# A change to a kernel

A Trainium2 kernel in Tile for eight cores. Each change is traced through the code before it is run; then its result is given, and at the end why.

## The reference

~~~python
import numpy as np
import jax
import jax.numpy as jnp
def _softmax(x, axis=-1):
    return jax.nn.softmax(x, axis=axis)
def _gelu(x):
    return jax.nn.gelu(x, approximate=True)
def _silu(x):
    return jax.nn.silu(x)
def _sigmoid(x):
    return jax.nn.sigmoid(x)
def _layernorm(x, axis=-1, eps=1e-05):
    m = jnp.mean(x, axis=axis, keepdims=True)
    v = jnp.var(x, axis=axis, keepdims=True)
    return (x - m) / jnp.sqrt(v + eps)
def _scatter_add(tgt, idx, src, axis=0):
    return tgt.at[idx].add(src)
def _segment_sum(src, seg, n):
    return jax.ops.segment_sum(src, seg, n)
kernel_name = 'mk_macaron_d1_jaxref_r8_5de910'
def setup_float32(seed: int=0):
    np.random.seed(seed)
    _w = jnp.asarray
    def _L0_attn_setup():
        import jax, jax.numpy as jnp
        import numpy as np
        BATCH, SEQ, D_MODEL, STATE_DIM = (8, 256, 128, 128)
        def _cayley_circulant_eigenvalues(a_params, n):
            half_n = n // 2
            a_full = jnp.zeros((n,), dtype=a_params.dtype)
            a_full = a_full.at[1:half_n].set(a_params[:half_n - 1])
            a_full = a_full.at[half_n + 1:].set(-a_params[:half_n - 1][::-1])
            omega = jnp.fft.fft(a_full).imag
            w2 = omega * omega
            denom = 1.0 + w2
            return ((1.0 - w2) / denom + 1j * (-2.0 * omega / denom)).astype(jnp.complex64)
        key = jax.random.key(0)
        k1, k2, k3, k4 = jax.random.split(key, 4)
        u = jax.random.normal(k1, (BATCH, SEQ, D_MODEL), dtype=jnp.float32)
        a_params = jax.random.normal(k2, (STATE_DIM // 2,), dtype=jnp.float32) * 0.1
        B_w = jax.random.normal(k3, (STATE_DIM, D_MODEL), dtype=jnp.float32) / np.sqrt(D_MODEL).astype(np.float32)
        C_w = jax.random.normal(k4, (D_MODEL, STATE_DIM), dtype=jnp.float32) / np.sqrt(STATE_DIM).astype(np.float32)
        D = jnp.zeros((D_MODEL,), dtype=jnp.float32)
        return {'u': u, 'a_params': a_params, 'B_w': B_w, 'C_w': C_w, 'D': D}
    _L0_attn_in = _L0_attn_setup()
    def _L0_ffn_setup():
        import jax, jax.numpy as jnp
        import numpy as np
        B, S, D = (4, 256, 128)
        E = 8
        F = 512
        T = B * S
        CAP = 160
        key = jax.random.key(0)
        k1, k2, k3, k4 = jax.random.split(key, 4)
        inputs = jax.random.normal(k1, (B, S, D), dtype=jnp.float32)
        gate_w = jax.random.normal(k2, (D, E), dtype=jnp.float32) / np.sqrt(D)
        w1 = jax.random.normal(k3, (E, D, F), dtype=jnp.float32) / np.sqrt(D)
        w2 = jax.random.normal(k4, (E, F, D), dtype=jnp.float32) / np.sqrt(F)
        return {'inputs': inputs, 'gate_w': gate_w, 'w1': w1, 'w2': w2}
    _L0_ffn_in = _L0_ffn_setup()
    _d = {'L0_attn_u': _L0_attn_in['u'], 'L0_attn_a_params': _L0_attn_in['a_params'], 'L0_attn_B_w': _L0_attn_in['B_w'], 'L0_attn_C_w': _L0_attn_in['C_w'], 'L0_attn_D': _L0_attn_in['D'], 'L0_ffn_gate_w': _L0_ffn_in['gate_w'], 'L0_ffn_w1': _L0_ffn_in['w1'], 'L0_ffn_w2': _L0_ffn_in['w2']}
    _x0 = _d['L0_attn_u']
    _d['L0_attn_u'] = jax.random.normal(jax.random.fold_in(jax.random.key(0), 1), (8, 512, 128), dtype=_x0.dtype)
    del _x0
    return _d
def reference_float32(L0_attn_u, L0_attn_a_params, L0_attn_B_w, L0_attn_C_w, L0_attn_D, L0_ffn_gate_w, L0_ffn_w1, L0_ffn_w2):
    def _L0_attn_ref(u, a_params, B_w, C_w, D):
        import jax, jax.numpy as jnp
        import numpy as np
        BATCH, SEQ, D_MODEL, STATE_DIM = (8, 256, 128, 128)
        def _cayley_circulant_eigenvalues(a_params, n):
            half_n = n // 2
            a_full = jnp.zeros((n,), dtype=a_params.dtype)
            a_full = a_full.at[1:half_n].set(a_params[:half_n - 1])
            a_full = a_full.at[half_n + 1:].set(-a_params[:half_n - 1][::-1])
            omega = jnp.fft.fft(a_full).imag
            w2 = omega * omega
            denom = 1.0 + w2
            return ((1.0 - w2) / denom + 1j * (-2.0 * omega / denom)).astype(jnp.complex64)
        n = B_w.shape[0]
        lambdas = _cayley_circulant_eigenvalues(a_params, n)
        Bu = jnp.einsum('bsd,nd->bsn', u, B_w)
        def step(h, bu_t):
            Wh = jnp.fft.ifft(lambdas * jnp.fft.fft(h.astype(jnp.float32))).real.astype(h.dtype)
            h_new = Wh + bu_t
            return (h_new, h_new)
        h0 = jnp.zeros((u.shape[0], n), dtype=u.dtype)
        _, hs = jax.lax.scan(step, h0, jnp.swapaxes(Bu, 0, 1))
        y = jnp.einsum('sbn,dn->bsd', hs, C_w) + D * u
        return y
    def _L0_ffn_ref(inputs, gate_w, w1, w2):
        import jax, jax.numpy as jnp
        import numpy as np
        B, S, D = (4, 256, 128)
        E = 8
        F = 512
        T = B * S
        CAP = 160
        tokens = inputs.reshape(-1, D)
        logits = tokens @ gate_w
        probs = jax.nn.softmax(logits, axis=-1)
        expert_idx = jnp.argmax(probs, axis=-1)
        mask1 = jax.nn.one_hot(expert_idx, E, dtype=tokens.dtype)
        pos = (jnp.cumsum(mask1, axis=0) - 1.0).astype(jnp.int32)
        sec_mask = mask1[:, :, None] * jax.nn.one_hot(pos, CAP, dtype=tokens.dtype)
        combine_weights = probs[:, :, None] * sec_mask
        expert_input = jnp.einsum('tec,td->ecd', sec_mask, tokens)
        h = jax.nn.relu(jnp.einsum('ecd,edf->ecf', expert_input, w1))
        expert_output = jnp.einsum('ecf,efd->ecd', h, w2)
        out = jnp.einsum('tec,ecd->td', combine_weights, expert_output)
        return out.reshape(inputs.shape)
    x = L0_attn_u
    x = x + 0.5 * _L0_ffn_ref(_layernorm(x, axis=-1), L0_ffn_gate_w, L0_ffn_w1, L0_ffn_w2)
    x = x + _L0_attn_ref(_layernorm(x, axis=-1), L0_attn_a_params, L0_attn_B_w, L0_attn_C_w, L0_attn_D)
    x = x + 0.5 * _L0_ffn_ref(_layernorm(x, axis=-1), L0_ffn_gate_w, L0_ffn_w1, L0_ffn_w2)
    return x
_drawn_inputs = setup_float32
def setup_float32(seed=0):
    import zlib
    import numpy as np
    out = dict(_drawn_inputs(seed))
    spreads = {'L0_attn_D': (0.0, 0.8)}
    factors = {}
    for name, (base, spread) in spreads.items():
        noise = np.random.default_rng([zlib.crc32(name.encode()), seed]).standard_normal(out[name].shape)
        drawn = base * np.exp(spread * noise) if base else spread * noise
        out[name] = jnp.asarray(drawn.astype(out[name].dtype))
    for name, factor in factors.items():
        out[name] = (out[name] * factor).astype(out[name].dtype)
    return out
def setup_inputs():
    return {k: jnp.asarray(v).astype(jnp.bfloat16) for k, v in setup_float32(0).items()}
def reference(**inputs):
    out = reference_float32(**{k: v.astype(jnp.float32) for k, v in inputs.items()})
    return jax.tree.map(lambda v: v.astype(jnp.bfloat16), out)
~~~

## The kernel

This version passes the check below. Parts that the changes do not touch are left out, as marked.

~~~python
from contextlib import ExitStack
import ml_dtypes
import numpy as np
import concourse.bass as bass
from concourse import mybir
BF = mybir.dt.bfloat16
F32 = mybir.dt.float32
F16 = mybir.dt.float16
ALU = mybir.AluOpType
AF = mybir.ActivationFunctionType
AX = mybir.AxisListType
CAP = 160
NE = 8
STEP = CAP + 1
def input_shard_spec():
    m = ("core_a", "core_b", "hbm")
    return {
        "L0_attn_u": (m, None, None),
        "L0_ffn_w1": (m, None, None),
        "L0_ffn_w2": (m, None, None),
    }
def _consts():
    i = np.arange(128)
    ident = np.eye(128)
    cen = np.eye(128) - 1.0 / 128
    tri = (i[:, None] <= i[None, :]).astype(np.float64)
    a2 = tri - 1.0
    a2m = a2 + 8192.0 * ident
    identm = -float(STEP) * ident
    slot = np.repeat(np.arange(1, CAP + 1), 2)[None, :].repeat(128, 0)
    swap = np.zeros((128, 128))
    for j in range(64):
        swap[j + 64, j] = -1.0
        swap[j, j + 64] = 1.0
    bf = np.concatenate([ident, cen, a2m, slot, a2, tri, identm, swap], 1).astype(ml_dtypes.bfloat16)
    n = i[:, None]
    k = np.arange(64)[None, :]
    ang = 2 * np.pi * ((n * k) % 128) / 128
    qre = np.cos(ang)
    qim = -np.sin(ang)
    qim[:, 0] = 1.0 - 2.0 * (i % 2)
    q1 = np.concatenate([qre, qim], 1)
    q2 = np.concatenate([qim, -qre], 1)
    pre = 2.0 / 128 * np.cos(ang)
    pre[:, 0] = 1.0 / 128
    pim = -2.0 / 128 * np.sin(ang)
    pim[:, 0] = (1.0 - 2.0 * (i % 2)) / 128
    p1 = np.concatenate([pre, pim], 1)
    p2 = np.concatenate([pim, -pre], 1)
    ssin = np.zeros((128, 128))
    nn = np.arange(1, 64)[:, None]
    s = -2.0 * np.sin(2 * np.pi * ((nn * k) % 128) / 128)
    ssin[0:63, :] = np.concatenate([s, s], 1)
    gs = np.zeros((128, 10))
    for e in range(8):
        gs[:, e] = -STEP * (8 - e) + i + 1
    for g in range(2):
        gs[:, 8 + g] = -STEP * (8 - i // 16) + 129 + 16 * g + i % 16
    w8 = np.tile(8.0 - np.arange(8), 4)[None, :].repeat(128, 0)
    fa = np.concatenate([ssin, gs, w8], 1).astype(np.float32)
    fq = np.concatenate([q1, q2, p1, p2], 1).astype(np.float32)
    pt = np.zeros((8, 128, 16), np.float32)
    for r in range(8):
        pt[r, :, 0] = 8 - r
        pt[r, :, 8:16] = (np.arange(8) < r).astype(np.float32)[None, :]
    return bf, fa, fq, pt
class K:
    pass
class Bank:
    def __init__(self):
        self.tile = None
        self.left = 0
        self.first = True
    def f32(self):
        return self.tile[:]
    def bf(self):
        return self.tile[:].bitcast(BF)
class Plan:
    HOP = 0.18
    SAME = {"V": 0.13, "A": 0.14, "G": 0.1, "P": 0.0, "S": 0.0}
    def __init__(self, avail):
        self.ops = []
        self.avail = dict(avail)
        self.writers, self.readers = {}, {}
    def op(self, eng, dur, fn, r=(), w=(), acc=(), lat=0.0):
        o = K()
        o.eng, o.fn, o.lat = eng, fn, lat
        o.dur = dur if isinstance(dur, dict) else {e: dur for e in eng}
        o.i = len(self.ops)
        o.deps, o.at = set(), 0.0
        for t in tuple(r):
            assert t in self.writers or t in self.avail, t
            o.deps |= set(self.writers.get(t, ()))
            o.at = max(o.at, self.avail.get(t, 0.0))
        for t in w:
            o.deps |= set(self.writers.get(t, ())) | set(self.readers.get(t, ()))
        for t in r:
            self.readers.setdefault(t, []).append(o.i)
        for t in w:
            self.writers.setdefault(t, []).append(o.i)
        for t in acc:
            self.writers.setdefault(t, []).append(o.i)
        o.banks = [t for t in {*r, *w, *acc} if isinstance(t, Bank)]
        for b in o.banks:
            b.left += 1
        self.ops.append(o)
    def run(self, t0, tiles, filler):
        ops = self.ops
        n = len(ops)
        succ = [[] for _ in ops]
        for o in ops:
            for d in o.deps:
                succ[d].append(o.i)
        rank = [0.0] * n
        for o in reversed(ops):
            tail = max((rank[k] for k in succ[o.i]), default=0.0)
            rank[o.i] = min(o.dur.values()) + o.lat + self.HOP + tail
        free = {e: t0 for e in "VAGPS"}
        banks = [(t0, t) for t in tiles]
        done = {}
        where = {}
        todo = set(range(n))
        waiting = {o.i: len(o.deps) for o in ops}
        ready = {i for i in todo if not waiting[i]}
        last_pe = t0
        while todo:
            best = None
            for i in ready:
                o = ops[i]
                fresh = [b for b in o.banks if b.tile is None]
                if len(fresh) > len(banks):
                    continue
                at = o.at
                if fresh:
                    at = max(at, sorted(t for t, _ in banks)[len(fresh) - 1] + self.HOP)
                for e in o.eng:
                    t = max(free[e], at)
                    for d in o.deps:
                        t = max(t, done[d] + (self.SAME[e] if where[d] == e and not ops[d].lat else self.HOP))
                    key = (t - 0.06 * 0, -rank[i], o.dur[e])
                    fin = t + o.dur[e]
                    if len(o.eng) > 1:
                        key = (t, -rank[i], fin)
                    if best is None or key < best[0]:
                        best = (key, i, e, t)
            assert best is not None, "out of banks"
            _, i, e, t = best
            o = ops[i]
            for b in o.banks:
                if b.tile is None:
                    banks.sort(key=lambda q: q[0])
                    b.tile = banks.pop(0)[1]
            if e == "P":
                filler(t - last_pe)
                last_pe = t + o.dur[e]
            o.fn(e)
            free[e] = t + o.dur[e]
            done[i] = t + o.dur[e] + o.lat
            where[i] = e
            for b in o.banks:
                b.left -= 1
                if not b.left:
                    banks.append((done[i], b.tile))
            todo.discard(i)
            ready.discard(i)
            for k in succ[i]:
                waiting[k] -= 1
                if not waiting[k]:
                    ready.add(k)
def kernel(tc, ins, outs):
    nc = tc.nc
    V, A, G, PE = nc.vector, nc.scalar, nc.gpsimd, nc.tensor
    bfc, fac, fqc, pt = _consts()
    d_bf = nc.inline_tensor(bfc, name="c_bf")
    d_fa = nc.inline_tensor(fac, name="c_fa")
    d_fq = nc.inline_tensor(fqc, name="c_fq")
    d_pt = nc.inline_tensor(pt, name="c_pt")
    out = outs[0]
    with ExitStack() as es:
        pool = es.enter_context(tc.sbuf_pool(name="sb", bufs=1))
        pp = es.enter_context(tc.psum_pool(name="ps", bufs=1))
        def T(shape, dt, name):
            return pool.tile(shape, dt, name=name)
        bank_tiles = [pp.tile([128, 512], F32, name=f"bank{k}") for k in range(8)]
        pfill = bank_tiles.pop()
        B = {}
        for s in (0, 1):
            B["m", s] = T([128, 8, 4], BF, f"mall{s}")
            B["c", s] = T([128, 8, 8], BF, f"call{s}")
            B["ya", s] = T([128, 8, 128], BF, f"ya{s}")
            B["yb", s] = T([128, 2, 128], BF, f"yb{s}")
        B["x", 0] = T([128, 8, 512], BF, "xall0")
        for c in range(4):
            B["x", 1, c] = T([128, 8, 128], BF, f"xall1{c}")
        fin = T([128, 8, 512], BF, "fin")
        cc = es.enter_context(
            tc.collective(
                replica_groups=[list(range(8))],
                shared_outs=[t[:] for t in B.values()] + [fin[:]],
                sems=11,
            )
        )
        es.enter_context(tc.manual_schedule())
        x0 = T([128, 4, 128], BF, "x0")
        cb = T([128, bfc.shape[1]], BF, "cb")
        fa = T([128, fac.shape[1]], F32, "fa")
        gate = T([128, 8], BF, "gate")
        ap_ = T([64, 1], BF, "ap_")
        ptt = T([128, 16], F32, "ptt")
        NB = 384 + 2 * CAP
        nc.sync.dma_start(out=x0[:], in_=ins["L0_attn_u"][0, :, :].rearrange("(c p) f -> p c f", c=4))
        nc.scalar.dma_start(out=cb[:, 0:256], in_=d_bf[:, 0:256])
        nc.scalar.dma_start(out=gate[:], in_=ins["L0_ffn_gate_w"][:, :])
        nc.scalar.dma_start(out=fa[:], in_=d_fa[:, :])
        nc.scalar.dma_start(out=ap_[:], in_=ins["L0_attn_a_params"][:].rearrange("(p a) -> p a", a=1))
        A.preload_act_table_set("natural_log_exp_and_others")
        nc.sync.dma_start(out=cb[:, 256:NB], in_=d_bf[:, 256:NB])
        pid = nc.sync.partition_id()
        nc.sync.dma_start(out=ptt[:].unsqueeze(1), in_=d_pt[bass.ds(pid, 1), :, :].rearrange("a p f -> p a f"))
        w1r = T([128, 512], BF, "w1r")
        w2 = T([128, 4, 128], BF, "w2")
        bw = T([128, 128], BF, "bw")
        cw = T([128, 128], BF, "cw")
        dv = T([128, 1], BF, "dv")
        fq = T([128, 512], F32, "fq")
        ident, cen, a2m = (cb[:, 128 * q:128 * q + 128] for q in range(3))
        slot = cb[:, 384:NB].rearrange("p (s b) -> p s b", b=2)
        slot1 = slot[:, :, 0]
        a2, tri, identm, swap = (cb[:, NB + 128 * q:NB + 128 * q + 128] for q in range(4))
        ssin = fa[:, 0:128]
        gs = fa[:, 128:138]
        w8 = fa[:, 138:170].rearrange("p (c e) -> p c e", c=4)
        q12, p1, p2 = fq[:, 0:256], fq[:, 256:384], fq[:, 384:512]
        eid8 = ptt[:, 0:1]
        ones = T([128, 128], BF, "ones")
        V.memset(ones[:], 1.0)
        dum = T([128, 512], BF, "dum")
        V.memset(dum[:], 0.0)
        eps = T([128, 1], F32, "eps")
        V.memset(eps[:], 1e-5)
        one = T([128, 1], F32, "one")
        V.memset(one[:], 1.0)
        zero32 = T([128, 32], F32, "zero32")
        V.memset(zero32[:], 0.0)
        E = T([128, 2, 130], F32, "E")
        V.memset(E[:, 0, 0:1], 1.0)
        V.memset(E[:, 1, 0:1], 0.0)
        prefb = T([128, 8], BF, "prefb")
        def fill(n):
            for _ in range(n):
                PE.matmul(pfill[:], lhsT=dum[:, 0:128], rhs=dum[:], start=True, stop=True)
        R = Plan({"x0": 2.8, "cb1": 2.8, "gate": 2.9, "fa": 3.4, "ap": 3.8, "cb2": 3.4, "ptt": 4.0, "const": 0.5})
        E_ = {"V": V, "A": A, "G": G, "P": PE}
        def v(dur, fn, r=(), w=()):
            R.op("V", dur, lambda e: fn(), r, w)
        def a(dur, fn, r=(), w=()):
            R.op("A", dur, lambda e: fn(), r, w)
        def g(dur, fn, r=(), w=(), lat=0.0):
            R.op("G", dur, lambda e: fn(), r, w, lat=lat)
        def p(dur, fn, r=(), w=(), acc=()):
            R.op("P", dur, lambda e: fn(), r, w, acc)
        def copy(da, dv_, out_, src, r, w):
            R.op("AV", {"A": da, "V": dv_},
                 lambda e: A.copy(out_, src()) if e == "A" else V.tensor_copy(out_, src()), r, w)
        def mm(o, l, r, start=True, stop=True):
            PE.matmul(o, lhsT=l, rhs=r, start=start, stop=stop)
        def send(dur_lat, sem, dst, src, r, w, pat="R p f -> S p R f", **kw):
            def fn():
                inc = cc.remote_dma_broadcast_einops(dst, src, remote_sem=cc.sems[sem], repeat=pat, **kw)
                cc.wait_inc(cc.sems[sem], inc, acquire=[dst])
            g(0.12, fn, r, w, lat=dur_lat)
        ghi = T([128, 8], BF, "ghi")
        glo = T([128, 8], BF, "glo")
        pg = Bank()
        p(0.02, lambda: mm(pg.f32()[:, 0:8], cen, gate[:]), ["cb1", "gate"], [pg])
        v(0.07, lambda: V.tensor_copy(ghi[:], pg.f32()[:, 0:8]), [pg], ["ghi"])
        v(0.08, lambda: V.tensor_tensor(glo[:], pg.f32()[:, 0:8], ghi[:], op=ALU.subtract), [pg, "ghi"], ["glo"])
        v(0.07, lambda: V.tensor_copy(prefb[:], ptt[:, 8:16]), ["ptt"], ["prefb"])
        def late(name, key, dst, src):
            g(0.05, lambda: G.memset(key, 0.0), ["sent0"], ["g" + name])
            R.op("S", 0.42, lambda e: nc.sync.dma_start(out=dst, in_=src), ["g" + name], [name], lat=1.9)
        om = T([128, 6], F32, "om")
        apf = T([64, 1], F32, "apf")
        pom = Bank()
        v(0.07, lambda: V.tensor_copy(apf[:], ap_[:]), ["ap"], ["apf"])
        p(0.1, lambda: mm(pom.f32()[:, 0:1], ssin[0:64, :], apf[:]), ["fa", "apf"], [pom])
        v(0.07, lambda: V.tensor_copy(om[:, 0:1], pom.f32()[:, 0:1]), [pom], ["om0"])
        v(0.07, lambda: V.tensor_tensor(om[:, 1:2], om[:, 0:1], om[:, 0:1], op=ALU.mult), ["om0"], ["om1"])
        v(0.07, lambda: V.tensor_scalar(om[:, 2:3], om[:, 1:2], 1.0, None, op0=ALU.add), ["om1"], ["om2"])
        v(0.07, lambda: V.tensor_scalar(om[:, 4:5], om[:, 1:2], -1.0, 1.0, op0=ALU.mult, op1=ALU.add), ["om1"], ["om4"])
        v(0.08, lambda: V.reciprocal(om[:, 3:4], om[:, 2:3]), ["om2"], ["om3"])
# ... lines 292 to 294 left out
        def table_level(k):
# ... lines 296 to 299 left out
            if k < 5:
                d = 0.13 + 0.001 * w
                v(d, lambda: V.tensor_scalar(t1[:], E[:, :, 1:1 + w], cm, None, op0=ALU.mult), prev, [f"et{k}"])
                v(d, lambda: V.scalar_tensor_tensor(E[:, 0, w + 1:w + 1 + w], E[:, 1, 1:1 + w], sm, t1[:, 0, :],
                                                    op0=ALU.mult, op1=ALU.subtract, reverse1=True),
# ... lines 305 to 329 left out
                def lg(c=c):
                    o = M.pl.f32()[:, 8 * c:8 * c + 8]
                    mm(o, M.tok(c), ghi[:], True, False)
                    mm(o, M.tok(c), glo[:], False, True)
# ... lines 334 to 342 left out
            v(0.1, lambda: V.tensor_tensor(eqw[:], eq[:], w8, op=ALU.mult), [f"eq{s}", "fa"], [f"eqw{s}"])
# ... lines 344 to 346 left out
            def count():
                with nc.allow_low_precision("small exact counts"):
                    V.tensor_reduce(cnt[:], mask[:].rearrange("p c e -> p e c"), axis=AX.X, op=ALU.add)
# ... lines 350 to 353 left out
            def pvf():
                for c in range(4):
                    mm(pv.f32()[:, 128 * c:128 * c + 128], M.fin_tok(c), cen)
# ... lines 357 to 360 left out
                def pwf():
                    for c in range(4):
                        o = pw.f32()[:, 8 * c:8 * c + 8]
                        mm(o, M.fin_tok(c), ghi[:], True, False)
                        mm(o, M.fin_tok(c), glo[:], False, True)
# ... lines 366 to 389 left out
        def expert(M, sizes, na, ng):
# ... lines 391 to 405 left out
            def own_pos():
                mm(po3(), a2, M.mask[:], True, False)
                for c in range(4):
                    mm(po3()[:, c:, :], ones[:], M.mask[:, c, :].unsqueeze(1).to_broadcast([128, 4 - c, 8]), False, False)
                for r in range(7):
                    mm(po3(), prefb[:, r:r + 1].to_broadcast([128, 128]), b4(B["c", s][:, r, :]), False, r == 6)
            p(0.4, own_pos, [f"mask{s}", f"call{s}", "cb3", "prefb"], [po])
            t8 = T([128, 4, 8], BF, f"t8{s}")
            gr = T([128, 4], BF, f"gr{s}")
            v(0.11, lambda: V.scalar_tensor_tensor(t8[:], po3(), float(STEP), M.mask[:], op0=ALU.min, op1=ALU.mult),
              [po, f"mask{s}"], [f"t8{s}"])
            def red():
                with nc.allow_low_precision("exact integers"):
                    V.tensor_reduce(gr[:], t8[:], axis=AX.X, op=ALU.add)
            v(0.1, red, [f"t8{s}"], [f"gr{s}"])
            pb = Bank()
            def pbf():
                for c in range(4):
                    o = pb.f32()[:, 128 * c:128 * c + 128]
                    mm(o, M.me[:, c:c + 1].to_broadcast([128, 128]), identm, True, False)
                    mm(o, gr[:, c:c + 1].to_broadcast([128, 128]), ident, False, True)
            p(0.53, pbf, [f"gr{s}", f"me{s}", "cb3"], [pb])
            gb = T([128, 512], F16, f"gb{s}")
            a(0.48, lambda: A.copy(gb[:], pb.f32()), [pb], [f"gb{s}"])
            st = M.st = [T([128, 512], BF, f"st{s}_{k}") for k in range(10)]
            for k in range(10):
                v(0.263, lambda k=k: V.tensor_scalar(st[k][:], gb[:], gs[:, k:k + 1], None, op0=ALU.is_equal),
                  [f"gb{s}", "fa"], [f"st{s}{k}"])
            px = Bank()
            q = [0]
            def gather(t, g0, n, key, span):
                def fn():
                    for jj in span:
                        j = 2 * g0 + jj
                        mm(px.f32()[:, 0:CAP], M.chunk(j // 4, j % 4), t[:, jj // 2, :, jj % 2], q[0] == 0, q[0] == 31)
                        q[0] += 1
                p(0.083 * len(span), fn, [key, f"xall{s}"], [], [px])
            g0 = 0
            for i, n in enumerate(sizes):
                t = T([128, n, CAP, 2], BF, f"oh{s}_{i}")
                v(0.065 + 0.168 * n, lambda t=t, g0=g0, n=n: V.tensor_tensor(
                    t[:], slot.unsqueeze(1).to_broadcast([128, n, CAP, 2]),
                    sl[:, g0:g0 + n, :].unsqueeze(2).to_broadcast([128, n, CAP, 2]), op=ALU.is_equal),
                  [f"sl{s}", "cb2"], [f"oh{s}{i}"])
                gather(t, g0, n, f"oh{s}{i}", range(2 * n))
                g0 += n
            for i in range(na):
                t = T([128, 1, CAP, 2], BF, f"oha{s}_{i}")
                d2 = T([128, 1, CAP, 2], BF, f"d2{s}_{i}")
                for j in range(2):
                    a(0.32, lambda j=j, d2=d2, g0=g0: A.activation(d2[:, 0, :, j], slot1, AF.Square, scale=-1.0,
                                                                  bias=sl[:, g0, j:j + 1]),
                      [f"sl{s}", "cb2"], [f"d2{s}{i}{j}"])
# ... lines 459 to 477 left out
            for half in range(2):
                ph = Bank()
                def hf(half=half, ph=ph):
                    for b in range(2):
                        mm(ph.f32()[:, b * CAP:(b + 1) * CAP], w1c[:, :, 2 * half + b], xe[:])
                def relu(e, half=half, ph=ph):
                    src = ph.f32()[:, 0:2 * CAP].rearrange("p (b s) -> p b s", b=2)
                    if e == "A":
                        A.activation(h[:, 2 * half:2 * half + 2, :], src, AF.Relu)
                    else:
                        V.tensor_scalar(h[:, 2 * half:2 * half + 2, :], src, 0.0, None, op0=ALU.max)
                p(0.17, hf, [f"xe{s}", "w1c"], [ph])
                R.op("AV", {"A": 0.32, "V": 0.4}, relu, [ph], [f"h{s}{half}"])
            y1 = T([128, 128], BF, f"y1{s}")
            y2 = T([32, 128], BF, f"y2{s}")
            py, py2 = Bank(), Bank()
            for half in range(2):
                def yf(half=half):
                    for f in (2 * half, 2 * half + 1):
                        mm(py.f32()[:, 0:128], h[:, f, 0:128], w2[:, f, :], f == 0, f == 3)
                p(0.13, yf, [f"h{s}{half}", "w2"], [py])
            for half in range(2):
                def yf2(half=half):
                    for f in (2 * half, 2 * half + 1):
                        mm(py2.f32()[0:32, 0:128], h[:, f, 128:160], w2[:, f, :], f == 0, f == 3)
                p(0.13, yf2, [f"h{s}{half}", "w2"], [py2])
            copy(0.16, 0.2, y1[:], lambda: py.f32()[:, 0:128], [py], [f"y1{s}"])
            copy(0.16, 0.2, y2[:], lambda: py2.f32()[0:32, 0:128], [py2], [f"y2{s}"])
            send(1.55, 4 * s + 3, B["ya", s][:], y1[:], [f"y1{s}"], [f"ya{s}", f"yo{s}"])
            send(1.4, 9 + s, B["yb", s][:], y2[:], [f"y2{s}", f"yo{s}"], [f"yb{s}"], pat="R (g p) f -> S (R p) g f",
                 sizes={"p": 16})
        def combine(M, c, pc):
            s = M.s
            def fn():
                for k in range(10):
                    rhs = B["ya", s][:, k, :] if k < 8 else B["yb", s][:, k - 8, :]
                    mm(pc.f32()[:, 0:128], M.st_tok(k, c), rhs, k == 0, k == 9)
            p(0.66, fn, [f"st{s}{k}" for k in range(10)] + [f"ya{s}", f"yb{s}"], [pc])
        M0 = K()
        M0.s, M0.fresh = 0, False
        send(3.4, 0, B["x", 0][:], x0[:].rearrange("p c d -> p (c d)"), ["x0"], ["xall0"])
        xT0 = T([128, 4, 128], BF, "xT0")
        M0.tok = M0.fin_tok = lambda c: xT0[:, c, :]
        M0.tokk = M0.fin_tokk = lambda c: f"xT0{c // 2}"
        M0.chunk = lambda r, c: B["x", 0][:, r, 128 * c:128 * c + 128]
        M0.st_tok = lambda k, c: M0.st[k][:, 128 * c:128 * c + 128]
        M0.pl = Bank()
        for half in range(2):
            q = Bank()
            def tf(half=half, q=q):
                for c in range(2):
                    PE.transpose(q.bf()[:, 128 * c:128 * c + 128], x0[:, 2 * half + c, :], ident)
            p(0.22, tf, ["x0", "cb1"], [q])
            copy(0.26, 0.2, xT0[:, 2 * half:2 * half + 2, :],
                 lambda q=q: q.bf()[:, 0:256].rearrange("p (c n) -> p c n", c=2), [q], [f"xT0{half}"])
        route(M0)
        late("cb3", cb[0:1, NB:NB + 1], cb[:, NB:], d_bf[:, NB:])
        late("w1r", w1r[0:1, 0:1], w1r[:], ins["L0_ffn_w1"][0, :, :])
        late("bw", bw[0:1, 0:1], bw[:], ins["L0_attn_B_w"][:, :])
        late("dv", dv[0:1, :], dv[:], ins["L0_attn_D"][:].rearrange("(p a) -> p a", a=1))
        late("cw", cw[0:1, 0:1], cw[:], ins["L0_attn_C_w"][:, :])
        late("fq", fq[0:1, 0:1], fq[:], d_fq[:, :])
        late("w2", w2[0:1, 0, 0:1], w2[:], ins["L0_ffn_w2"][0, :, :].rearrange("(p a) d -> p a d", a=4))
        w1c = T([128, 128, 4], BF, "w1c")
        pw1 = Bank()
        p(0.27, lambda: mm(pw1.f32(), cen, w1r[:]), ["w1r", "cb1"], [pw1])
        copy(0.48, 0.6, w1c[:].rearrange("p b a -> p (b a)"), lambda: pw1.f32(), [pw1], ["w1c"])
        a(0.31, lambda: A.copy(tabT[:], E[:, :, 0:128]), [f"E{x}{k}" for x in "cs" for k in range(8)], ["tabT"])
        pt_ = Bank()
        def ttf():
            for h in range(2):
                PE.transpose(pt_.bf()[:, 128 * h:128 * h + 128], tabT[:, h, :], ident)
        p(0.13, ttf, ["tabT"], [pt_])
        copy(0.26, 0.25, tab[:], lambda: pt_.bf()[:, 0:256], [pt_], ["tab"])
        a(0.3, lambda: A.activation(r1[:], ident, AF.Copy, scale=E[:, 0, 128:129]), ["Ec7"], ["r1"])
        v(0.26, lambda: V.scalar_tensor_tensor(rot[:], swap, E[:, 1, 128:129], r1[:], op0=ALU.mult, op1=ALU.add),
          ["Es7", "r1", "cb3"], ["rot"])
        bsum = T([128, 1], F32, "bsum")
        bcp = T([128, 128], F32, "bcp")
# ... lines 557 to 574 left out
        def m12f():
            mm(pn.f32()[:, 0:128], p1, cwT[:])
            mm(pn.f32()[:, 128:256], p2, cwT[:])
# ... lines 578 to 580 left out
        x1 = [T([128, 128], BF, f"x1_{c}") for c in range(4)]
        x2 = [T([128, 128], BF, f"x2_{c}") for c in range(4)]
# ... lines 583 to 597 left out
        pr = [T([128, 256], BF, f"prod{c}") for c in range(4)]
# ... lines 599 to 604 left out
        def block(c):
            pc, q, pv, pG, py, q2 = (Bank() for _ in range(6))
            combine(M0, c, pc)
            v(0.27, lambda: V.scalar_tensor_tensor(x1[c][:], pc.f32()[:, 0:128], M0.w[:, c:c + 1], x0[:, c, :],
                                                   op0=ALU.mult, op1=ALU.add), [pc, "w0", "x0"], [f"x1{c}"])
            v(0.2, lambda: V.bn_stats(stt[:, c, :], x1[c][:]), [f"x1{c}"], [f"bn{c}"])
            v(0.08, lambda: V.bn_aggr(mv[:, c, :], stt[:, c, :]), [f"bn{c}"], [f"mv{c}"])
            a(0.19, lambda: A.activation(rs[:, c:c + 1], mv[:, c, 1:2], AF.Ln, bias=eps[:]), [f"mv{c}"], [f"ln{c}"])
            a(0.1, lambda: A.activation(rs[:, c:c + 1], rs[:, c:c + 1], AF.Exp, scale=-0.5), [f"ln{c}"], [f"rss{c}"])
            p(0.07, lambda: PE.transpose(q.bf()[:, 0:128], x1[c][:], ident), [f"x1{c}"], [q])
            copy(0.16, 0.13, xTs[c][:], lambda: q.bf()[:, 0:128], [q], [f"xTs{c}"])
            p(0.2, lambda: mm(pv.f32()[:, 0:384], xTs[c][:], vrhs[:]), [f"xTs{c}", "vrhs"], [pv])
            v(0.4, lambda: V.scalar_tensor_tensor(pr[c][:], pv.f32()[:, 0:256], rs[:, c:c + 1], tab[:],
                                                  op0=ALU.mult, op1=ALU.mult), [pv, f"rss{c}", "tab"], [f"pr{c}"])
            a(0.25, lambda: A.activation(pdc[c][:], pv.f32()[:, 256:384], AF.Copy, scale=rs[:, c:c + 1]),
              [pv, f"rss{c}"], [f"pdc{c}"])
            def trif():
                for h in range(2):
                    mm(pG.f32()[:, 0:128], pr[c][:, 128 * h:128 * h + 128], tri, h == 0, h == 1)
            p(0.13, trif, [f"pr{c}", "cb3"], [], [pG])
            if c:
                p(0.1, lambda: mm(pG.f32()[:, 128:129], rot[:], gl[:, c - 1:c]), [f"gl{c - 1}", "rot"], [], [pG])
                v(0.07, lambda: V.tensor_copy(car[:, c:c + 1], pG.f32()[:, 128:129]), [pG], [f"car{c}"])
            if c < 3:
                v(0.07, lambda: V.tensor_tensor(gl[:, c:c + 1], pG.f32()[:, 127:128], car[:, c:c + 1], op=ALU.add),
                  [pG] + ([f"car{c}"] if c else ["const"]), [f"gl{c}"])
            v(0.4, lambda: V.scalar_tensor_tensor(
                hh[c][:], pG.f32()[:, 0:128].unsqueeze(1).to_broadcast([128, 2, 128]), car[:, c:c + 1], tabT[:],
                op0=ALU.add, op1=ALU.mult), [pG, "tabT"] + ([f"car{c}"] if c else ["const"]), [f"hh{c}"])
            p(0.07, lambda: mm(py.f32()[:, 0:128], ident, x1[c][:], True, False), [f"x1{c}"], [py])
            p(0.07, lambda: mm(py.f32()[:, 0:128], ident, pdc[c][:], False, False), [f"pdc{c}"], [py])
            def yf():
                for h in range(2):
                    mm(py.f32()[:, 0:128], hh[c][:, h, :], m12[:, h, :], False, h == 1)
            p(0.13, yf, [f"hh{c}", "m12"], [py])
            copy(0.16, 0.2, x2[c][:], lambda: py.f32()[:, 0:128], [py], [f"x2{c}"])
            def bx():
                incs.append(cc.remote_dma_broadcast_einops(
                    B["x", 1, c][:], x2[c][:], remote_sem=cc.sems[4], repeat="R p f -> S p R f"))
                if len(incs) == 4:
                    cc.wait_inc(cc.sems[4], sum(incs), acquire=[B["x", 1, k][:] for k in range(4)])
            R.op("G", 0.12, lambda e: bx(), [f"x2{c}"], ["xall1"], lat=1.6)
            p(0.07, lambda: PE.transpose(q2.bf()[:, 0:128], x2[c][:], ident), [f"x2{c}"], [q2])
            copy(0.16, 0.13, xT1[:, 128 * c:128 * c + 128], lambda: q2.bf()[:, 0:128], [q2], [f"xT1{c}"])
        for c in range(4):
            block(c)
        route(M1)
        pxf = Bank()
        xf = T([128, 4, 128], BF, "xf")
        def xff():
            for c in range(4):
                mm(pxf.f32()[:, 128 * c:128 * c + 128], M1.fin_tok(c), ident)
        p(0.27, xff, [f"xT1{c}" for c in range(4)], [pxf])
        copy(0.48, 0.6, xf[:].rearrange("p c d -> p (c d)"), lambda: pxf.f32(), [pxf], ["xf"])
        expert(M1, (1, 2, 3, 3, 2, 2), 2, 1)
        x3 = T([128, 4, 128], BF, "x3")
        for c in range(4):
            pc = Bank()
            combine(M1, c, pc)
            v(0.27, lambda c=c, pc=pc: V.scalar_tensor_tensor(
                x3[:, c, :], pc.f32()[:, 0:128], M1.w[:, c:c + 1], xf[:, c, :], op0=ALU.mult, op1=ALU.add),
              [pc, "w1", "xf"], [f"x3{c}"])
        send(3.4, 8, fin[:], x3[:].rearrange("p c d -> p (c d)"), [f"x3{c}" for c in range(4)], ["fin"])
        R.op("S", 0.4, lambda e: nc.sync.dma_start(out=out.rearrange("r (p c) f -> p r (c f)", c=4), in_=fin[:]),
             ["fin"], ["out"], lat=5.0)
        fill(4)
        R.run(2.8, bank_tiles, lambda gap: fill(int((gap - 0.1) / 0.3)) if gap > 0.4 else None)
~~~

## The check

Each version is built for the chip and then run in the instruction-level simulator with its race detector on. The run must end, and the outputs must be finite and agree with the reference within bounds. A version can fail by a data race, a semaphore race, a deadlock, NaN or inf, wrong values, a read of memory that it has not written, or a refusal by the build. The simulator fills memory that was never written with NaN and refuses most reads of bytes that still belong to an earlier tile. Tile gives a tile its slot at its first write; tiles of one tag take their slots in the order in which the code first writes them, while other ready work may be reordered; a deadlock over slots is found when the kernel is built.

## Change 1, to the kernel above

~~~diff
--- before.py
+++ after.py
@@ -32,7 +32,6 @@
     for j in range(64):
         swap[j + 64, j] = -1.0
         swap[j, j + 64] = 1.0
-    bf = np.concatenate([ident, cen, a2m, slot, a2, tri, identm, swap], 1).astype(ml_dtypes.bfloat16)
     n = i[:, None]
     k = np.arange(64)[None, :]
     ang = 2 * np.pi * ((n * k) % 128) / 128
@@ -57,13 +56,16 @@
     for g in range(2):
         gs[:, 8 + g] = -STEP * (8 - i // 16) + 129 + 16 * g + i % 16
     w8 = np.tile(8.0 - np.arange(8), 4)[None, :].repeat(128, 0)
-    fa = np.concatenate([ssin, gs, w8], 1).astype(np.float32)
+    pt = np.zeros((8, 16))
+    for r in range(8):
+        pt[r, 0] = 8 - r
+        pt[r, 8:16] = np.arange(8) < r
+    pt = pt.reshape(1, 128).repeat(128, 0)
+    fa = np.concatenate([ssin, gs, w8, pt], 1).astype(np.float32).view(ml_dtypes.bfloat16)
+    b16 = lambda *x: np.concatenate(x, 1).astype(ml_dtypes.bfloat16)
+    bf = np.ascontiguousarray(np.concatenate([b16(ident, cen, a2m, slot), fa, b16(a2, tri, identm, swap)], 1)).view(np.float32)
     fq = np.concatenate([q1, q2, p1, p2], 1).astype(np.float32)
-    pt = np.zeros((8, 128, 16), np.float32)
-    for r in range(8):
-        pt[r, :, 0] = 8 - r
-        pt[r, :, 8:16] = (np.arange(8) < r).astype(np.float32)[None, :]
-    return bf, fa, fq, pt
+    return bf, fq
 class K:
     pass
 class Bank:
@@ -76,7 +78,8 @@
     def bf(self):
         return self.tile[:].bitcast(BF)
 class Plan:
-    HOP = 0.18
+    HOP = 0.19
+    LOOK = 0.12
     SAME = {"V": 0.13, "A": 0.14, "G": 0.1, "P": 0.0, "S": 0.0}
     def __init__(self, avail):
         self.ops = []
@@ -124,7 +127,7 @@
         ready = {i for i in todo if not waiting[i]}
         last_pe = t0
         while todo:
-            best = None
+            cand = []
             for i in ready:
                 o = ops[i]
                 fresh = [b for b in o.banks if b.tile is None]
@@ -133,18 +136,17 @@
                 at = o.at
                 if fresh:
                     at = max(at, sorted(t for t, _ in banks)[len(fresh) - 1] + self.HOP)
+                opts = []
                 for e in o.eng:
                     t = max(free[e], at)
                     for d in o.deps:
                         t = max(t, done[d] + (self.SAME[e] if where[d] == e and not ops[d].lat else self.HOP))
-                    key = (t - 0.06 * 0, -rank[i], o.dur[e])
-                    fin = t + o.dur[e]
-                    if len(o.eng) > 1:
-                        key = (t, -rank[i], fin)
-                    if best is None or key < best[0]:
-                        best = (key, i, e, t)
-            assert best is not None, "out of banks"
-            _, i, e, t = best
+                    opts.append((t + o.dur[e], t, e))
+                _, t, e = min(opts)
+                cand.append((t, -rank[i], i, e))
+            assert cand, "out of banks"
+            t, _, i, e = min(cand)
+            _, t, i = min((r_, t_, i_) for t_, r_, i_, e_ in cand if e_ == e and t_ <= t + self.LOOK)
             o = ops[i]
             for b in o.banks:
                 if b.tile is None:
@@ -170,11 +172,9 @@
 def kernel(tc, ins, outs):
     nc = tc.nc
     V, A, G, PE = nc.vector, nc.scalar, nc.gpsimd, nc.tensor
-    bfc, fac, fqc, pt = _consts()
+    bfc, fqc = _consts()
     d_bf = nc.inline_tensor(bfc, name="c_bf")
-    d_fa = nc.inline_tensor(fac, name="c_fa")
     d_fq = nc.inline_tensor(fqc, name="c_fq")
-    d_pt = nc.inline_tensor(pt, name="c_pt")
     out = outs[0]
     with ExitStack() as es:
         pool = es.enter_context(tc.sbuf_pool(name="sb", bufs=1))
@@ -202,21 +202,20 @@
         )
         es.enter_context(tc.manual_schedule())
         x0 = T([128, 4, 128], BF, "x0")
-        cb = T([128, bfc.shape[1]], BF, "cb")
-        fa = T([128, fac.shape[1]], F32, "fa")
+        cb32 = T([128, bfc.shape[1]], F32, "cb")
+        cb = cb32[:].bitcast(BF)
         gate = T([128, 8], BF, "gate")
         ap_ = T([64, 1], BF, "ap_")
         ptt = T([128, 16], F32, "ptt")
-        NB = 384 + 2 * CAP
+        NA = 384 + 2 * CAP
+        NB = NA + 2 * 298
+        pid = V.partition_id()
         nc.sync.dma_start(out=x0[:], in_=ins["L0_attn_u"][0, :, :].rearrange("(c p) f -> p c f", c=4))
-        nc.scalar.dma_start(out=cb[:, 0:256], in_=d_bf[:, 0:256])
+        nc.scalar.dma_start(out=cb32[:, 0:128], in_=d_bf[:, 0:128])
         nc.scalar.dma_start(out=gate[:], in_=ins["L0_ffn_gate_w"][:, :])
-        nc.scalar.dma_start(out=fa[:], in_=d_fa[:, :])
         nc.scalar.dma_start(out=ap_[:], in_=ins["L0_attn_a_params"][:].rearrange("(p a) -> p a", a=1))
         A.preload_act_table_set("natural_log_exp_and_others")
-        nc.sync.dma_start(out=cb[:, 256:NB], in_=d_bf[:, 256:NB])
-        pid = nc.sync.partition_id()
-        nc.sync.dma_start(out=ptt[:].unsqueeze(1), in_=d_pt[bass.ds(pid, 1), :, :].rearrange("a p f -> p a f"))
+        nc.sync.dma_start(out=cb32[:, 128:NB // 2], in_=d_bf[:, 128:NB // 2])
         w1r = T([128, 512], BF, "w1r")
         w2 = T([128, 4, 128], BF, "w2")
         bw = T([128, 128], BF, "bw")
@@ -224,9 +223,10 @@
         dv = T([128, 1], BF, "dv")
         fq = T([128, 512], F32, "fq")
         ident, cen, a2m = (cb[:, 128 * q:128 * q + 128] for q in range(3))
-        slot = cb[:, 384:NB].rearrange("p (s b) -> p s b", b=2)
+        slot = cb[:, 384:NA].rearrange("p (s b) -> p s b", b=2)
         slot1 = slot[:, :, 0]
         a2, tri, identm, swap = (cb[:, NB + 128 * q:NB + 128 * q + 128] for q in range(4))
+        fa = cb[:, NA:NB].bitcast(F32)
         ssin = fa[:, 0:128]
         gs = fa[:, 128:138]
         w8 = fa[:, 138:170].rearrange("p (c e) -> p c e", c=4)
@@ -235,7 +235,7 @@
         ones = T([128, 128], BF, "ones")
         V.memset(ones[:], 1.0)
         dum = T([128, 512], BF, "dum")
-        V.memset(dum[:], 0.0)
+        G.memset(dum[:], 0.0)
         eps = T([128, 1], F32, "eps")
         V.memset(eps[:], 1e-5)
         one = T([128, 1], F32, "one")
@@ -246,10 +246,10 @@
         V.memset(E[:, 0, 0:1], 1.0)
         V.memset(E[:, 1, 0:1], 0.0)
         prefb = T([128, 8], BF, "prefb")
-        def fill(n):
+        def fill(n, w=256):
             for _ in range(n):
-                PE.matmul(pfill[:], lhsT=dum[:, 0:128], rhs=dum[:], start=True, stop=True)
-        R = Plan({"x0": 2.8, "cb1": 2.8, "gate": 2.9, "fa": 3.4, "ap": 3.8, "cb2": 3.4, "ptt": 4.0, "const": 0.5})
+                PE.matmul(pfill[:, 0:w], lhsT=dum[:, 0:128], rhs=dum[:, 0:w], start=True, stop=True)
+        R = Plan({"x0": 2.8, "cb1": 2.8, "gate": 2.7, "fa": 3.4, "ap": 3.4, "cb2": 3.4, "const": 0.5})
         E_ = {"V": V, "A": A, "G": G, "P": PE}
         def v(dur, fn, r=(), w=()):
             R.op("V", dur, lambda e: fn(), r, w)
@@ -275,6 +275,7 @@
         p(0.02, lambda: mm(pg.f32()[:, 0:8], cen, gate[:]), ["cb1", "gate"], [pg])
         v(0.07, lambda: V.tensor_copy(ghi[:], pg.f32()[:, 0:8]), [pg], ["ghi"])
         v(0.08, lambda: V.tensor_tensor(glo[:], pg.f32()[:, 0:8], ghi[:], op=ALU.subtract), [pg, "ghi"], ["glo"])
+        v(0.07, lambda: V.tensor_copy(ptt[:], fa[:, bass.ds(pid * 16 + 170, 16)]), ["fa"], ["ptt"])
         v(0.07, lambda: V.tensor_copy(prefb[:], ptt[:, 8:16]), ["ptt"], ["prefb"])
         def late(name, key, dst, src):
             g(0.05, lambda: G.memset(key, 0.0), ["sent0"], ["g" + name])
@@ -428,9 +429,15 @@
             gb = T([128, 512], F16, f"gb{s}")
             a(0.48, lambda: A.copy(gb[:], pb.f32()), [pb], [f"gb{s}"])
             st = M.st = [T([128, 512], BF, f"st{s}_{k}") for k in range(10)]
+            std = T([128, 512], BF, f"std{s}")
+            def stf(e, k):
+                if e == "V":
+                    V.tensor_scalar(st[k][:], gb[:], gs[:, k:k + 1], None, op0=ALU.is_equal)
+                else:
+                    A.activation(std[:], gb[:], AF.Square, scale=-1.0, bias=gs[:, k:k + 1])
+                    A.activation(st[k][:], std[:], AF.Relu, scale=-1.0, bias=one[:])
             for k in range(10):
-                v(0.263, lambda k=k: V.tensor_scalar(st[k][:], gb[:], gs[:, k:k + 1], None, op0=ALU.is_equal),
-                  [f"gb{s}", "fa"], [f"st{s}{k}"])
+                R.op("AV", {"A": 1.1, "V": 0.263}, lambda e, k=k: stf(e, k), [f"gb{s}", "fa"], [f"st{s}{k}"])
             px = Bank()
             q = [0]
             def gather(t, g0, n, key, span):
@@ -503,8 +510,8 @@
                 p(0.13, yf2, [f"h{s}{half}", "w2"], [py2])
             copy(0.16, 0.2, y1[:], lambda: py.f32()[:, 0:128], [py], [f"y1{s}"])
             copy(0.16, 0.2, y2[:], lambda: py2.f32()[0:32, 0:128], [py2], [f"y2{s}"])
-            send(1.55, 4 * s + 3, B["ya", s][:], y1[:], [f"y1{s}"], [f"ya{s}", f"yo{s}"])
-            send(1.4, 9 + s, B["yb", s][:], y2[:], [f"y2{s}", f"yo{s}"], [f"yb{s}"], pat="R (g p) f -> S (R p) g f",
+            send(1.3, 4 * s + 3, B["ya", s][:], y1[:], [f"y1{s}"], [f"ya{s}", f"yo{s}"])
+            send(1.2, 9 + s, B["yb", s][:], y2[:], [f"y2{s}", f"yo{s}"], [f"yb{s}"], pat="R (g p) f -> S (R p) g f",
                  sizes={"p": 16})
         def combine(M, c, pc):
             s = M.s
@@ -531,7 +538,7 @@
             copy(0.26, 0.2, xT0[:, 2 * half:2 * half + 2, :],
                  lambda q=q: q.bf()[:, 0:256].rearrange("p (c n) -> p c n", c=2), [q], [f"xT0{half}"])
         route(M0)
-        late("cb3", cb[0:1, NB:NB + 1], cb[:, NB:], d_bf[:, NB:])
+        late("cb3", cb32[0:1, NB // 2:NB // 2 + 1], cb32[:, NB // 2:], d_bf[:, NB // 2:])
         late("w1r", w1r[0:1, 0:1], w1r[:], ins["L0_ffn_w1"][0, :, :])
         late("bw", bw[0:1, 0:1], bw[:], ins["L0_attn_B_w"][:, :])
         late("dv", dv[0:1, :], dv[:], ins["L0_attn_D"][:].rearrange("(p a) -> p a", a=1))
@@ -621,7 +628,7 @@
             def trif():
                 for h in range(2):
                     mm(pG.f32()[:, 0:128], pr[c][:, 128 * h:128 * h + 128], tri, h == 0, h == 1)
-            p(0.13, trif, [f"pr{c}", "cb3"], [], [pG])
+            p(0.13, trif, [f"pr{c}", "cb3"], [f"tri{c}"], [pG])
             if c:
                 p(0.1, lambda: mm(pG.f32()[:, 128:129], rot[:], gl[:, c - 1:c]), [f"gl{c - 1}", "rot"], [], [pG])
                 v(0.07, lambda: V.tensor_copy(car[:, c:c + 1], pG.f32()[:, 128:129]), [pG], [f"car{c}"])
@@ -631,7 +638,7 @@
             v(0.4, lambda: V.scalar_tensor_tensor(
                 hh[c][:], pG.f32()[:, 0:128].unsqueeze(1).to_broadcast([128, 2, 128]), car[:, c:c + 1], tabT[:],
                 op0=ALU.add, op1=ALU.mult), [pG, "tabT"] + ([f"car{c}"] if c else ["const"]), [f"hh{c}"])
-            p(0.07, lambda: mm(py.f32()[:, 0:128], ident, x1[c][:], True, False), [f"x1{c}"], [py])
+            p(0.07, lambda: mm(py.f32()[:, 0:128], ident, x1[c][:], True, False), [f"x1{c}", f"tri{c}"], [py])
             p(0.07, lambda: mm(py.f32()[:, 0:128], ident, pdc[c][:], False, False), [f"pdc{c}"], [py])
             def yf():
                 for h in range(2):
@@ -643,7 +650,7 @@
                     B["x", 1, c][:], x2[c][:], remote_sem=cc.sems[4], repeat="R p f -> S p R f"))
                 if len(incs) == 4:
                     cc.wait_inc(cc.sems[4], sum(incs), acquire=[B["x", 1, k][:] for k in range(4)])
-            R.op("G", 0.12, lambda e: bx(), [f"x2{c}"], ["xall1"], lat=1.6)
+            R.op("G", 0.12, lambda e: bx(), [f"x2{c}"], acc=["xall1"], lat=1.6)
             p(0.07, lambda: PE.transpose(q2.bf()[:, 0:128], x2[c][:], ident), [f"x2{c}"], [q2])
             copy(0.16, 0.13, xT1[:, 128 * c:128 * c + 128], lambda: q2.bf()[:, 0:128], [q2], [f"xT1{c}"])
         for c in range(4):
@@ -667,5 +674,5 @@
         send(3.4, 8, fin[:], x3[:].rearrange("p c d -> p (c d)"), [f"x3{c}" for c in range(4)], ["fin"])
         R.op("S", 0.4, lambda e: nc.sync.dma_start(out=out.rearrange("r (p c) f -> p r (c f)", c=4), in_=fin[:]),
              ["fin"], ["out"], lat=5.0)
-        fill(4)
-        R.run(2.8, bank_tiles, lambda gap: fill(int((gap - 0.1) / 0.3)) if gap > 0.4 else None)
+        fill(5, 512)
+        R.run(2.8, bank_tiles, lambda gap: fill(int((gap - 0.25) / 0.14)) if gap > 0.4 else None)
~~~

### Trace

1. The diff, in order.
   - `_consts`: `pt` becomes an (8,16) table flattened to 128 columns and appended to `fa`; `fa` is viewed as bf16 and spliced between `slot` and `a2`; the whole array is viewed as float32.
   - `Plan`: `HOP` is 0.19, `LOOK` is new, and the choice of the next op is rewritten.
   - Loads: `cb32` is an F32 tile, `cb` its BF view, `fa` a view of `cb`. The `fa` and `ptt` DMAs go. `pid` moves to the vector engine.
   - `dum` is cleared on gpsimd; `fill` takes a width; `ptt` is written by a new vector copy at a runtime offset.
   - `std` tiles are added, and `st` may be made on the scalar engine.
   - Modelled send latencies fall; the `cb3` load is indexed in F32; the `tri{c}` key is added; the `xall1` send uses `acc`; filler sizes change.

2. Widths of the packed constant. `ident, cen, a2m` give 384 and `slot` gives 320, so NA = 704. `fa` is 128 + 10 + 32 + 128 = 298 floats, 596 bf16 columns, so NB = 1300. The tail is 512 columns. The total is 1812 bf16, or 906 floats. NA and NB are even, so `cb[:, NA:NB].bitcast(F32)` begins at float column 352, byte 1408, a multiple of 4 as the Trainium skill asks in its SBUF page. The views agree with the packing.

3. Are all bytes of `cb32` written before they are read? The first DMA fills floats 0:128, which is bf16 0:256, `ident` and `cen`. The second fills 128:650, which is bf16 256:1300: `a2m`, `slot` and `fa`. `late("cb3", ...)` fills 650:906: `a2`, `tri`, `identm`, `swap`. No gap or overlap remains. The visible users of the last part (`own_pos`, `pbf`, `rot`, `trif`) all list "cb3". The one-element memset at float 650 lies in the part that its DMA overwrites, and its key "gcb3" precedes that DMA.

4. Could bf16 pairs seen as float32 be NaN? The exponent of each float comes from the upper bf16, which is finite in every constant (largest about 8192). The DMA is F32 to F32, so no cast occurs either.

5. `ptt`. For core 0 the slice `pid * 16 + 170` covers 170:186; for core 3, 218:234; for core 7, 282:298, the last column of `fa`. Row r holds 8 - r at entry 0 and the `< r` mask at 8:16, as the old table did, repeated over the partitions. `pid = V.partition_id()` is taken on the engine that uses it, so the register is in the right stream. Source and destination are both F32 in SBUF. The key "ptt" leaves `avail` but is in `writers` before `prefb` is declared, so the assertion in `op` holds for it. Use of `eid8` in the left-out part of `expert` is created later too.

6. Scheduler: can it emit a consumer before its producer? `ready` admits an op only when `waiting` reaches 0, that is, after every dependency has been emitted. Each candidate is `(t, -rank, i, e)`; the second `min` unpacks in that order, keeps the same engine and starts within 0.12, and takes the highest rank. It only picks from `cand`, whose members already have enough free banks. The emitted order stays topological, and all cores emit one identical order, because no duration depends on `pid`.

7. Could the new order interleave accumulation groups? `own_pos`, `trif`, `pbf` and `combine` emit their whole groups inside one function. The two `yf` halves in `expert` both write `py`, so the second depends on the first. `gather` uses `q[0]` at emission, so whichever span is first gets `start`, and the trip with q = 31 gets `stop`. In `pG`, `trif` and the `rot` matmul use columns 0:128 and 128:129. The second start clears the bits of the bank but not the data, per the Trainium skill's PSUM page, and neither group continues afterwards. Either order gives the same values.

8. Could the planner run out of banks? Seven tiles remain after `bank_tiles.pop()`, and a block names six. A held `py` would be the danger, since its first matmul needs only `x1{c}`. The new read of `tri{c}` stops `py` being taken before `trif` has run, when `pG` is already held and `pv` is close to release. `pc` is freed by the `x1` op and `q` by the copy to `xTs`. A later block's `pc`, `q` or `pv` could still be taken early, but their consumers need no fresh bank until `pG`, and ranks favour the older block. This is not a full proof: the planner's order cannot be computed with parts of `route` and `table_level` left out. It remains a residual risk ending at `assert cand`.

9. The scalar form of `st`. `std` = (gs - gb)², with integer differences. `gb` is bounded by 161·8 = 1288 plus small terms, exact in F16. The difference 0 gives Relu(1) = 1; ±1 gives 0; larger ones stay negative after bf16 rounding and give 0. This equals `is_equal`. The single `std` is rewritten for each k, but both activations are emitted together on one engine and Tile orders the tile's accesses. `one` is F32 [128,1] and is written before `R.run`. `Square` and `Relu` are functions the kernel already runs.

10. The `xall1` sends. With `acc`, the four have no edge between them, so order may vary. `incs` grows per emitted send; with 1, 2 and 3 entries no wait is made, and on the fourth `wait_inc` takes `sum(incs)` and acquires all four buffers. Every trip's count is therefore included whichever c is last. `gather` reads `xall1` after all four were declared, so it depends on all four, including the one that waits. No other send uses semaphore 4 (the visible ones are 0, 3, 7, 8, 9, 10).

11. `dum` and `fill`. `G.memset(dum[:])` is on SBUF, legal for gpsimd, and precedes `fill(5, 512)` in program order; Tile adds the cross-engine wait. Fill widths of 256 and 512 floats fit one bank, and `pfill` is never read. Send latencies enter only the model, as `wait_inc` is still issued.

12. Space: `cb32` takes 3624 bytes where `cb` and `fa` took 2432 + 680; `std` adds 2 KiB. This growth is small.

13. Weighing. No certain fault was met. The riskiest new access is the runtime slice `fa[:, bass.ds(pid * 16 + 170, 16)]`, closed by 282 + 16 = 298 and by `pid` living on the vector engine. The remaining doubt is an exhausted bank list at build. A pass is the forecast.

Verdict before the run: it passes the check (chance of passing: 83 in 100).

### Result

The version passed the check.

## Why change 1 passed

A near version produced NaN or inf:

~~~text
concourse.bass_interp.WorkerFailure: Worker process crashed during simulation: 1 (exit code 1), 2 (exit code 1), 3 (exit code 1), 4 (exit code 1), 5 (exit code 1), 6 (exit code 1)
Worker 1 raised bass_rust.NonfiniteError: c_bf has 128 nan elements, 0.09578544061302681%
(The other workers' errors are in this exception's `raised`, and on stderr.)
~~~

From that version to this one:

~~~diff
--- before.py
+++ after.py
@@ -64,5 +64,5 @@
     fa = np.concatenate([ssin, gs, w8, pt], 1).astype(np.float32).view(ml_dtypes.bfloat16)
     b16 = lambda *x: np.concatenate(x, 1).astype(ml_dtypes.bfloat16)
-    bf = np.concatenate([b16(ident, cen, a2m, slot), fa, b16(a2, tri, identm, swap)], 1)
+    bf = np.ascontiguousarray(np.concatenate([b16(ident, cen, a2m, slot), fa, b16(a2, tri, identm, swap)], 1)).view(np.float32)
     fq = np.concatenate([q1, q2, p1, p2], 1).astype(np.float32)
     return bf, fq
@@ -203,5 +203,6 @@
         es.enter_context(tc.manual_schedule())
         x0 = T([128, 4, 128], BF, "x0")
-        cb = T([128, bfc.shape[1]], BF, "cb")
+        cb32 = T([128, bfc.shape[1]], F32, "cb")
+        cb = cb32[:].bitcast(BF)
         gate = T([128, 8], BF, "gate")
         ap_ = T([64, 1], BF, "ap_")
@@ -211,9 +212,9 @@
         pid = V.partition_id()
         nc.sync.dma_start(out=x0[:], in_=ins["L0_attn_u"][0, :, :].rearrange("(c p) f -> p c f", c=4))
-        nc.scalar.dma_start(out=cb[:, 0:256], in_=d_bf[:, 0:256])
+        nc.scalar.dma_start(out=cb32[:, 0:128], in_=d_bf[:, 0:128])
         nc.scalar.dma_start(out=gate[:], in_=ins["L0_ffn_gate_w"][:, :])
         nc.scalar.dma_start(out=ap_[:], in_=ins["L0_attn_a_params"][:].rearrange("(p a) -> p a", a=1))
         A.preload_act_table_set("natural_log_exp_and_others")
-        nc.sync.dma_start(out=cb[:, 256:NB], in_=d_bf[:, 256:NB])
+        nc.sync.dma_start(out=cb32[:, 128:NB // 2], in_=d_bf[:, 128:NB // 2])
         w1r = T([128, 512], BF, "w1r")
         w2 = T([128, 4, 128], BF, "w2")
@@ -538,5 +539,5 @@
                  lambda q=q: q.bf()[:, 0:256].rearrange("p (c n) -> p c n", c=2), [q], [f"xT0{half}"])
         route(M0)
-        late("cb3", cb[0:1, NB:NB + 1], cb[:, NB:], d_bf[:, NB:])
+        late("cb3", cb32[0:1, NB // 2:NB // 2 + 1], cb32[:, NB // 2:], d_bf[:, NB // 2:])
         late("w1r", w1r[0:1, 0:1], w1r[:], ins["L0_ffn_w1"][0, :, :])
         late("bw", bw[0:1, 0:1], bw[:], ins["L0_attn_B_w"][:, :])
~~~

The packed constant could most easily have broken in the load that carries `fa`. The near version kept the array as bfloat16 and loaded `d_bf[:, 256:NB]`, which is 1300 - 256 = 1044 columns on 128 rows, 133632 elements. The message's 128 NaN elements are 0.0957854% of exactly that count, which no other load of `d_bf` has (32768 and 65536 elements), so it was this load that was refused. In it every float32 of `fa` was read as two bfloat16 numbers, and a low half is arbitrary mantissa bits. The integers of `gs`, `w8` and `pt` leave at most the top few of those bits set, so the NaN patterns come from the sines of `ssin`.

This version ends the packing in `.view(np.float32)` and loads `cb32[:, 128:NB // 2]`. Each block starts at an even bfloat16 column, so the floats of `fa` are read whole. A pair of ordinary bfloat16 constants takes its exponent from the upper one, which is finite. Compute then reads the same bytes through `bitcast`.

The deciding rule is the checker's, by the message: the elements of a load's source are tested for NaN in the dtype of the view through which it is read, and the near version's load read `d_bf` with no bitcast, so as bfloat16. The bytes were sound in both versions; the near version on a chip is not run.

The trace in hindsight. The forecast was right, and step 4 decided it: the upper bfloat16 of each pair sets the exponent, and the load is F32 to F32. Step 2 supports it, with NA = 704 and NB = 1300 both even. Step 13 named the runtime slice riskiest, though the near version's failure lay in the packing.

Step 10 has one false phrase, "including the one that waits": `cc.wait_inc` only declares the count, and later accesses of the four acquired buffers wait.

Step 8 leaned on a guess, "ranks favour the older block", with lines of `route` and `table_level` left out. The pass settles that doubt for the checker: the list of banks was not exhausted.

To carry over. When float32 constants are packed into an array of a narrower dtype, check what the dtype of the view that each load reads makes of the split halves: this simulator rejects NaN patterns in that view, even in bytes that compute reads only through a bitcast.
